# A change to a kernel

A Trainium2 kernel in raw Bass. Each change is traced through the code before it is run; then its result is given, and at the end why.

## The inputs

The reference program's inputs, by name, type and shape:

~~~text
x: float32 [2, 256, 64, 64]
L0_conv_gn_scale: float32 [256]
L0_conv_gn_bias: float32 [256]
L0_conv_w_qkv: float32 [768, 256]
L0_conv_b_qkv: float32 [768]
L0_conv_w_proj: float32 [256, 256]
L0_conv_b_proj: float32 [256]
L1_conv_bn1_g: float32 [256]
L1_conv_bn1_b: float32 [256]
L1_conv_qkv_dw: float32 [256, 1, 3, 3]
L1_conv_qkv_pw: float32 [768, 256]
L1_conv_rel_table: float32 [961, 8]
L1_conv_nq_g: float32 [8, 32]
L1_conv_nq_b: float32 [8, 32]
L1_conv_nk_g: float32 [8, 32]
L1_conv_nk_b: float32 [8, 32]
L1_conv_out_dw: float32 [256, 1, 3, 3]
L1_conv_out_pw: float32 [256, 256]
L1_conv_bn2_g: float32 [256]
L1_conv_bn2_b: float32 [256]
L1_conv_mlp_w: float32 [256, 256]
L2_conv_Wq: float32 [128, 256]
L2_conv_bq: float32 [128]
L2_conv_Wk: float32 [128, 256]
L2_conv_bk: float32 [128]
L2_conv_Wv: float32 [128, 256]
L2_conv_bv: float32 [128]
L2_conv_Wcat: float32 [1, 256]
L2_conv_Wexp: float32 [256, 128]
L2_conv_bexp: float32 [256]
L3_conv_gamma: float32 [256]
L3_conv_beta: float32 [256]
~~~

## The kernel

This version passes the check below. Parts that the changes do not touch are left out, as marked.

~~~python
from contextlib import ExitStack
import concourse.bass as bass
from concourse import mybir
F32 = mybir.dt.float32
BF16 = mybir.dt.bfloat16
U32 = mybir.dt.uint32
ALU = mybir.AluOpType
ACT = mybir.ActivationFunctionType
AX = mybir.AxisListType
ds = bass.ds
P = 128
B, C, IMG = 2, 256, 64
HW = IMG * IMG
KT = C // P
TB = 512
NTB = HW // TB
# ... lines 17 to 41 left out
SUM_SLOT, INV_SLOT = 2, 3
PROJ_SLOTS = (5, 7)
# ... lines 44 to 49 stand in the diff
HEADS1, RS = 8, 16
D1 = C // HEADS1
NKEY = RS * RS
JT = NKEY // P
REP = IMG // RS
TABLE = 2 * RS - 1
ROWS = TB // IMG
PAD = IMG + 2
TAPS = [(dy, dx) for dy in range(3) for dx in range(3)]
PE_TAPS = (4, 3)
VAR_ROWS = 64
# ... lines 61 to 77 left out
VEC, NVEC = {}, 0
# ... lines 79 to 81 left out
ARENA_WORDS = 36128
# ... lines 83 to 85 left out
def build(nc, x, w_qkv_t, w_proj_t, vectors, w1_t, w_out_t, mlp_t, k_norm, rel_table, w2_qk, w2_v_t, w2_exp_t, out):
    ctx = ExitStack()
    with ctx:
        def sb(name, shape, dt=F32):
            return ctx.enter_context(nc.sbuf_tensor(name, shape, dt))
        def sem(name):
            return ctx.enter_context(nc.semaphore(name))
        X = sb("X", [P, B, KT, HW])
        vec = sb("vec", [P, NVEC])
        ident = sb("ident", [P, P])
# ... lines 96 to 100 left out
        def col(name, k=0, n=1):
            return vec[:, VEC[name] + k:VEC[name] + k + n]
# ... lines 103 to 122 left out
        late = carver(0, ARENA_WORDS)
# ... lines 124 to 153 left out
        H = late([P, KT, PAD, PAD])
# ... lines 155 to 160 left out
        stats1 = late([P, KT, B, NTB, 6])
        mv1 = late([P, KT, 2])
        bn = late([P, 4, KT])
# ... lines 164 to 185 left out
        def carve(n, *names, **sizes):
            used[0] += n
            part = spare[:, used[0] - n:used[0]]
            return part.rearrange(f"p ({' '.join(names)}) -> p {' '.join(names)}", **sizes) if names else part
        table_words = table[:, :, :].rearrange("p h n -> p (h n)")
        w_mlp = table_words[:, 0:KT * C].rearrange("p (k c) -> p k c", k=KT)
        w2q = table_words[:, KT * C:(KT + 2) * C].rearrange("p (k c) -> p k c", k=2)
        w2v = table_words[:, (KT + 2) * C:(KT + 3) * C].rearrange("p (k c) -> p k c", k=KT)
        w2e = table_words[:, (KT + 3) * C:(KT + 4) * C]
        u_all = carve(KT * P, "k", "c", k=KT)
# ... lines 196 to 213 stand in the diff
        top_f = late([P, KT, 8])
        count = late([P, C])
        pick = carve(KT * C, "k", "c", k=KT)
        pick_t = carve(KT * C, "k", "c", k=KT)
        g3 = late([P, KT, 2, B])
        st3 = late([P, 6, KT, B])
# ... lines 220 to 222 left out
        misc = ctx.enter_context(nc.psum_tensor("misc", [P, TB], F32))
        bank = [st[0][:, 0, :], st[0][:, 1, :], st[1][:, 0, :], st[1][:, 1, :], mx[0][:, :], mx[1][:, :],
# ... lines 225 to 231 stand in the diff
        ch_mean_ready = sem("ch_mean_ready")
        group_mean_ready = sem("group_mean_ready")
# ... lines 234 to 272 left out
        early_stats = sem("early_stats")
# ... lines 274 to 284 left out
        h_ready = sem("h_ready")
        conv_part = sem("conv_part")
        conv_taken = sem("conv_taken")
        conv_step = sem("conv_step")
# ... lines 289 to 311 left out
        x_added = sem("x_added")
        mlp_in = sem("mlp_in")
        mlp_ready = sem("mlp_ready")
        mlp_added = sem("mlp_added")
        l2_a = sem("l2_a")
        l2_b = sem("l2_b")
        mix_a = sem("mix_a")
        mix_b = sem("mix_b")
        gate_ready = sem("gate_ready")
        s_relu_ready = sem("s_relu_ready")
        x3_ready = sem("x3_ready")
        sq3_ready = sem("sq3_ready")
        turned3 = sem("turned3")
        xt_ready = sem("xt_ready")
# ... lines 326 to 331 stand in the diff
        pick_ready = sem("pick_ready")
        pick_turned = sem("pick_turned")
# ... lines 334 to 338 left out
        out_ready = [sem(f"out_ready{k}") for k in range(KT)]
        stored = sem("stored")
# ... lines 341 to 349 left out
        def convs(n, i):
            return (i + n * NTB) * KT
        def dve_steps(n):
            return KT * (len(TAPS) - PE_TAPS[n % 2] - 1)
        def conv_steps(n, i):
            return i * dve_steps(n) + NTB * sum(dve_steps(c) for c in range(n))
        x_t = x.rearrange("b (k p) h w -> b p k (h w)", p=P)
        out_t = out.rearrange("b (k p) h w -> b p k (h w)", p=P)
# ... lines 358 to 368 stand in the diff
                        sp.dma_start(wproj2[half * DH:(half + 1) * DH, :, :],
                                     w_proj_t.rearrange("(h d) o -> d h o", d=DH)).then_inc(weights_loaded, 16)
            def load_weights():
                for dst, src in ((w1, w1_t), (w_out, w_out_t)):
                    sp.dma_start(dst[:, :, :], src.rearrange("(k p) o -> p k o", p=P)).then_inc(weights1_loaded, 16)
                sp.dma_start(k_gb[:, :, :], k_norm).then_inc(weights1_loaded, 16)
            def load_late_weights():
                sp.wait_ge(bias_part, B * KT)
                for dst, src in ((w_mlp, mlp_t), (w2v, w2_v_t)):
                    sp.dma_start(dst[:, :, :], src.rearrange("(k p) o -> p k o", p=P)).then_inc(weights2_loaded, 16)
                sp.dma_start(w2q[:, :, :], w2_qk).then_inc(weights2_loaded, 16)
                sp.dma_start(w2e[:, :], w2_exp_t).then_inc(weights2_loaded, 16)
            def load_table():
                for r in range(P // RS):
                    first = rel_table[:, r * TABLE:r * TABLE + BIAS_RUN]
                    src = bass.AP(first.tensor, first.offset, [[1, RS], [TABLE * TABLE, HEADS1], [1, BIAS_RUN]])
                    sp.dma_start(table[r * RS:(r + 1) * RS, :, 0:BIAS_RUN], src).then_inc(table_loaded, 16)
# ... lines 386 to 394 stand in the diff
            load_late_weights()
            store_out()
        @block.gpsimd
        def _(pool):
# ... lines 399 to 401 left out
            pool.memset(ident[:, :], 0.0).then_inc(pool_chain, 1)
# ... lines 403 to 416 left out
            def later_constants():
                pool.wait_ge(consts_ready, CONSTS)
                for n, name in enumerate(("dw1", "dw2")):
                    for k in range(KT):
                        for t in range(PE_TAPS[n]):
                            pool.tensor_scalar(diag[n][:, k, t, :], ident[:, :], col(name, k * 9 + t), 0.0,
                                               ALU.mult, ALU.add).then_inc(diag_ready, 1)
# ... lines 424 to 432 left out
                for half in range(KT):
# ... lines 434 to 436 left out
                    pool.wait_ge(pool1_chain, 3 + half)
                    pool.affine_select(out=rows, in_=rows, compare_op=ALU.is_ge, fill=0.0, base=D1 - 1,
                                       pattern=[[-1, NTB * P]], channel_multiplier=D1).then_inc(diag_ready, 1)
            pool.sem_inc(pool_sums, POOL_PAIRS)
            pool.sem_inc(pool_total_ready, 1)
            def sums(g):
                for j in range(1, POOL_PAIRS):
                    pool.wait_ge(exp_done, exps(g, j))
                    if j == 1:
                        pool.wait_ge(pool_total_ready, g + 1)
                        pool.tensor_tensor(acc_pool[:, :, :], prob[:, 0, :, :], prob[:, 1, :, :],
                                           ALU.add).then_inc(pool_sums, 2)
                    else:
                        pool.wait_ge(pool_sums, pool_summed(g, j - 1))
                        pool.tensor_tensor(acc_pool[:, :, :], acc_pool[:, :, :], prob[:, j % NBUF, :, :],
                                           ALU.add).then_inc(pool_sums, 1)
                pool.wait_ge(pool_sums, pool_summed(g, POOL_PAIRS - 1))
                pool.tensor_tensor(pool_total[:, :], acc_pool[:, 0, :], acc_pool[:, 1, :],
                                   ALU.add).then_inc(pool_total_ready, 1)
            for b in range(B):
# ... lines 457 to 460 left out
                with pool.Fori(0, NH) as h:
                    hh = h + b * NH
                    pool.wait_ge(y_added, hh * (NTB * KT) + KT)
                    pool.wait_ge(weights_loaded, 16 * 5)
# ... lines 465 to 469 left out
            pool.memset(H[:, :, :, :], 0.0).then_inc(border_ready, 1)
            later_constants()
        @block.scalar
        def _(act):
            def attention_layer():
                def prepare(hh, tail):
# ... lines 476 to 479 left out
                    for i in range(NTB):
                        cols = slice(i * TB, (i + 1) * TB)
                        act.wait_ge(qk_ready, hh * NTB + (i + 1))
                        for dst, half in ((q_hh[q, cols], q), (k_hl[k, cols], k)):
                            act.activation(dst, st[i // 2 % 2][half, i % 2, :], ACT.Identity,
                                           bias=b_head[half, 0:1]).then_inc(hi_done, 1)
# ... lines 486 to 499 left out
                def step(g, tb, tail, turn):
                    for j in range(NPAIR):
# ... lines 502 to 507 left out
                        act.activation(prob[:, j % NBUF, :, :], st[j % 2][:, :, :], ACT.Exp,
                                       scale=SCALE0).then_inc(exp_done, 1)
# ... lines 510 to 520 left out
                act.sem_inc(o_copied, 1)
                for b in range(B):
                    act.wait_ge(group_var_ready, b + 1)
                    act.activation(gn[:, 3, :], misc[:, 4:4 + KT], ACT.Sqrt, bias=eps[:, 0:1]).then_inc(sd_ready, 1)
                    prepare(b * NH, tail=False)
                    with act.Fori(0, NH - 1) as h:
# ... lines 527 to 529 left out
                    copy_out((b + 1) * NH * NTB - 1)
            def later_layers():
# ... lines 532 to 544 stand in the diff
                        n = (b * NTB + i) * KT
                        for m in range(KT):
                            act.wait_ge(q_ready, n + m + 1)
                            q_bank = bank[i % 2 * 2 + m][:, :]
                            act.activation(H[:, m, 1 + i * ROWS:1 + (i + 1) * ROWS, 1:1 + IMG],
                                           q_bank.rearrange("p (r c) -> p r c", c=IMG), ACT.Copy).then_inc(q_kept, 1)
                            if i > 0:
                                act.wait_ge(q_var_part, n - KT + m + 1)
                            act.activation(q_sq[:, m, :], q_bank, ACT.Square).then_inc(q_sq_ready, 1)
# ... lines 554 to 569 left out
                def layer1():
                    act.wait_ge(var1_ready, 1)
                    sqrt_of(bn[:, 0, :], mv1[:, :, 1], 0).then_inc(sd1_ready, 1)
# ... lines 573 to 576 left out
                        keys_and_queries(b)
                        outputs(b)
# ... lines 579 to 617 stand in the diff
            later_layers()
        @block.vector
        def _(dve):
            def attention_layer():
# ... lines 622 to 626 left out
                dve.sem_inc(mx_free, 2)
                dve.sem_inc(dve_sums, DVE_PAIRS)
                dve.sem_inc(y_added, KT)
# ... lines 630 to 632 left out
                dve.memset(k_h1[0:1, :], 1.0)
                link(dve.memset(k_h1[LO_ROW:LO_ROW + 1, :], 1.0))
# ... lines 635 to 644 stand in the diff
                        dve.wait_ge(early_stats, KT * NTB)
                    for k in range(KT):
# ... lines 647 to 655 left out
                    dve.tensor_tensor(gn[:, 4, :], gn[:, 4, :], gn[:, 1, :], ALU.add).then_inc(ch_spread_ready, 1)
# ... lines 657 to 664 left out
                    dve.tensor_tensor(b_v[:, :], misc[:, 16:16 + KT], col("b_v", 0, KT), ALU.add).then_inc(bv_ready, 1)
                    dve.wait_ge(out_bias_ready, b + 1)
                    dve.tensor_tensor(b_out[:, :], misc[:, 24:24 + KT], col("b_proj", 0, KT), ALU.add).then_inc(b_out_ready, 1)
                    dve.wait_ge(b_out_ready, b + 1)
                def prepare(hh, h, tail):
# ... lines 670 to 681 left out
                    for i in range(NTB + LAG):
# ... lines 683 to 685 left out
                        if i < NTB:
                            cols = slice(i * TB, (i + 1) * TB)
                            for dst, half, hi in ((q_lm[k, cols], q, q_hh[q, cols]), (k_hl[q, cols], k, k_hl[k, cols])):
                                dve.wait_ge(hi_done, (hh * NTB + i) * PARTS + 2)
                                dve.scalar_tensor_tensor(dst, st[i // 2 % 2][half, i % 2, :], b_head[half, 0:1], hi,
                                                         ALU.add, ALU.subtract).then_inc(lo_done, 1)
# ... lines 692 to 711 left out
                def pair_sum(g, i):
# ... lines 713 to 716 left out
                    else:
                        dve.wait_ge(dve_sums, dve_summed(g, i - 1))
                        dve.tensor_tensor(acc_dve[:, :, :], acc_dve[:, :, :], prob[:, j % NBUF, :, :],
                                          ALU.add).then_inc(dve_sums, 1)
                def all_sums(g):
                    pair_sum(g, DVE_PAIRS - 1)
                    dve.wait_ge(dve_sums, dve_summed(g, DVE_PAIRS - 1))
                    dve.tensor_tensor(total[:, :], acc_dve[:, 0, :], acc_dve[:, 1, :], ALU.add).then_inc(dve_folded, 1)
                    dve.wait_ge(dve_folded, g + 1)
                    dve.wait_ge(pool_total_ready, g + 2)
                    dve.tensor_tensor(total[:, :], total[:, :], pool_total[:, :], ALU.add).then_inc(total_ready, 1)
# ... lines 728 to 734 left out
                def add_out(g, tb, m, to):
                    dve.wait_ge(proj_ready, g * KT + (m + 1))
                    y = Y[:, m, ds(tb * TB, TB)]
                    dve.tensor_tensor(to[:, m, ds(tb * TB, TB)], misc[:, :], y, ALU.add).then_inc(y_added, 1)
# ... lines 739 to 768 left out
                def next_stats(b):
                    def f(j):
# ... lines 771 to 777 stand in the diff
                                    dve.wait_ge(layer0_done, 1)
                                    dve.bn_stats(first_stats[:, k, j - 1, :], X[:, 0, k, (j - 1) * TB:j * TB])\
                                        .then_inc(early_stats, 1)
                    return f
                for b in range(B):
                    if b == 0:
                        dve.wait_ge(weights_loaded, 16 * 5)
# ... lines 785 to 793 left out
                    dve.sem_inc(layer0_done, 1)
                    dve.wait_ge(layer0_done, b + 1)
            def later_layers():
                chain1 = [0]
                def link1(ins):
                    chain1[0] += 1
                    ins.then_inc(dve1_chain, 1)
                    dve.wait_ge(dve1_chain, chain1[0])
                def batch_stats(g, beta, n):
# ... lines 803 to 813 stand in the diff
                    last.then_inc(var1_ready, 1)
                    dve.wait_ge(var1_ready, n)
                    dve.wait_ge(sd1_ready, n)
                    link1(dve.reciprocal(bn[:, 1, :], bn[:, 0, :]))
                    link1(dve.tensor_tensor(bn[:, 2, :], bn[:, 1, :], col(g, 0, KT), ALU.mult))
                    link1(dve.tensor_tensor(bn[:, 1, :], mv1[:, :, 0], bn[:, 2, :], ALU.mult))
                    dve.tensor_tensor(bn[:, 3, :], col(beta, 0, KT), bn[:, 1, :], ALU.subtract).then_inc(affine1_ready, 1)
# ... lines 821 to 827 left out
                def convolve(n, name, after=None):
                    out_of = Z
                    def blk(i):
                        steps = conv_steps(n, i)
                        first = PE_TAPS[n % 2]
                        for t in range(first, 9):
                            dy, dx = TAPS[t]
                            for k in range(KT):
# ... lines 836 to 838 left out
                                if t == first:
                                    dve.wait_ge(conv_part, convs(n, i) + (k + 1))
# ... lines 841 to 843 left out
                                else:
                                    if t == first + 1:
                                        dve.wait_ge(conv_taken, convs(n, i) + (k + 1 + KT))
                                    else:
                                        dve.wait_ge(conv_step, steps + ((t - first - 2) * KT + k + 1))
                                    dve.scalar_tensor_tensor(dst, src, w, dst, ALU.mult, ALU.add).then_inc(conv_step, 1)
# ... lines 850 to 858 left out
                def downsample(b):
                    dve.wait_ge(conv_step, conv_steps(2 * b + 1, 0))
# ... lines 861 to 905 left out
                def keys(b):
# ... lines 907 to 934 left out
                    for m in range(KT):
                        dve.wait_ge(kk_ready, b * KT + m + 1)
                        link1(dve.tensor_tensor(kv[:, m, :], bank[6][:, m * P:(m + 1) * P], mean32[:, :], ALU.mult))
                        dve.tensor_scalar(kvg[:, m, :], kv[:, m, :], col("nq_g", m), None, ALU.mult).then_inc(kvm_ready, 1)
# ... lines 939 to 942 left out
                    for m in range(KT):
                        dve.wait_ge(bias_part, b * KT + m + 1)
                        dve.tensor_scalar(bias_v[:, m, :], bank[4 + m][:, 0:NKEY], 1.0 / D1, kv_c[:, m:m + 1],
                                          ALU.mult, ALU.add).then_inc(bias_v_ready, 1)
# ... lines 947 to 967 left out
                def add_attention(b):
                    def f(i):
                        n = (i + b * NTB) * KT
                        for m in range(KT):
                            dve.wait_ge(pw_ready, n + (m + 1))
                            xx = X[:, b, m, ds(i * TB, TB)]
                            dve.tensor_tensor(xx, bank[2 + m][:, :], xx, ALU.add).then_inc(x_added, 1)
# ... lines 975 to 990 stand in the diff
                        convolve(2 * b + 1, "dw2", add_attention(b))
                    dve.wait_ge(x_added, B * NTB * KT + KT)
                    batch_stats("bn2_g", "bn2_b", 2)
                def layer2_weights():
                    dve.wait_ge(l2_a, 1)
                    link1(dve.tensor_copy(u_col[:, :], bank[6][:, 0:KT]))
                    for k in range(KT):
                        dve.tensor_scalar(u_all[:, k, :], ones[:, :], u_col[:, k:k + 1], None, ALU.mult)
                    dve.tensor_scalar(b2all[:, 0, :], ones[:, :], col("bq"), None, ALU.mult)
                    dve.tensor_scalar(b2all[:, 1, :], ones[:, :], col("bk"), None, ALU.mult).then_inc(l2_b, 1)
                    dve.wait_ge(l2_a, 2)
                    link1(dve.tensor_copy(c2[:, 2:3], bank[6][:, 8:9]))
                    link1(dve.tensor_tensor(c2[:, 1:2], bank[6][:, 7:8], c2[:, 2:3], ALU.subtract))
# ... lines 1004 to 1035 stand in the diff
                        n = b * (HW // P) + c
                        dve.wait_ge(turned3, n + 1)
                        dve.tensor_copy(xt[:, n % 4, :], bank[2 + n % 2][:, 0:C]).then_inc(xt_ready, 1)
                def layer3():
                    dve.wait_ge(x3_ready, B * NTB * KT)
                    dve.wait_ge(sq3_ready, B * NTB * KT)
                    for q in range(2):
                        for b in range(B):
                            last = dve.tensor_reduce(tot3[:, :, q, b], sums3[:, q, b, :, :], AX.X, ALU.add)
                    last.then_inc(norm3_ready, 1)
                    dve.wait_ge(nrm3_ready, 1)
                    link1(dve.tensor_scalar(st3[:, 1, :, :], st3[:, 0, :, :], 1e-12, None, ALU.max))
                    link1(dve.reciprocal(st3[:, 0, :, :], st3[:, 1, :, :]))
# ... lines 1049 to 1054 stand in the diff
                        last.then_inc(gram_scaled, 1)
                        dve.wait_ge(gram_turned, b + 1)
                        for m in range(KT):
                            if b == 0:
                                last = dve.tensor_scalar(cos[:, m, :], bank[6 + m][:, 0:C], st3[:, 0, m, b:b + 1], None,
# ... lines 1060 to 1103 left out
                    dve.tensor_tensor(st3[:, 2, :, :], sq, st3[:, 5, :, :], ALU.subtract).then_inc(var3_ready, 1)
                    dve.wait_ge(sd3_ready, 1)
                    link1(dve.reciprocal(st3[:, 1, :, :], st3[:, 3, :, :]))
                    for k in range(KT):
                        last = dve.tensor_scalar(st3[:, 4, k, :], st3[:, 1, k, :], col("gamma", k), None, ALU.mult)
                    link1(last)
                    link1(dve.tensor_tensor(st3[:, 2, :, :], mean, st3[:, 4, :, :], ALU.mult))
                    for k in range(KT):
                        last = dve.tensor_scalar(st3[:, 5, k, :], st3[:, 2, k, :], -1.0, col("beta", k), ALU.mult, ALU.add)
# ... lines 1113 to 1127 stand in the diff
            later_layers()
        @block.tensor
        def _(pe):
            def attention_layer():
                pe.wait_ge(consts_ready, CONSTS)
                pe.wait_ge(weights_loaded, 16 * 5)
                pe.sem_inc(pv_done, NBUF)
# ... lines 1135 to 1210 left out
                def scores(g, tb, j):
                    cols = ds(tb * TB, TB)
# ... lines 1213 to 1288 left out
            def later_layers():
                def taps(n, name_i, i):
                    for k in range(KT):
# ... lines 1292 to 1297 left out
                        last.then_inc(conv_part, 1)
                def queries(b):
                    pe.wait_ge(conv_step, conv_steps(2 * b + 1, 0))
# ... lines 1301 to 1346 left out
                def outputs(b):
                    pe.wait_ge(q_rs_ready, b + 1)
                    for i in range(NTB):
                        n = (b * NTB + i) * KT
                        for m in range(KT):
                            half = slice(m * VAR_ROWS, (m + 1) * VAR_ROWS)
# ... lines 1353 to 1362 left out
                def pointwise(b, i):
                    n = (i + b * NTB) * KT
                    pe.wait_ge(conv_step, conv_steps(2 * b + 1, i) + dve_steps(1))
                    for m in range(KT):
                        pe.wait_ge(x_added, n + (m + 1))
                        for k in range(KT):
                            last = pe.matmul(bank[2 + m][:, :], w_out[:, k, m * P:(m + 1) * P], Z[:, k, ds(i * TB, TB)],
# ... lines 1370 to 1381 stand in the diff
                        pe.wait_ge(q_kept, (b + 1) * NTB * KT)
                        outputs(b)
                        pe.wait_ge(o_placed, (b + 1) * NTB * KT + KT)
                        taps(2 * b + 1, 1, 0)
                        with pe.Fori(1, NTB) as i:
# ... lines 1387 to 1389 left out
                def layer2_weights():
                    for k in range(KT):
                        pe.matmul(bank[6][:, k:k + 1], w2q[:, 0, k * P:(k + 1) * P], col("wq_c"), start=True, stop=False)
                        last = pe.matmul(bank[6][:, k:k + 1], w2q[:, 1, k * P:(k + 1) * P], col("wk_c"),
                                         start=False, stop=True)
                    last.then_inc(l2_a, 1)
                    pe.wait_ge(l2_b, 1)
                    pe.matmul(bank[6][:, 7:8], b2all[:, 0, :], col("wq_c"), start=True, stop=False)
                    pe.matmul(bank[6][:, 7:8], b2all[:, 1, :], col("wk_c"), start=False, stop=True)
                    for k in range(KT):
# ... lines 1400 to 1426 stand in the diff
                        last = pe.matmul(bank[n % 2][:, :], u_all[:, k, :], X[:, b, k, i * TB:(i + 1) * TB],
                                         start=(k == 0), stop=(k == KT - 1))
                    last.then_inc(gate_ready, 1)
                def turn(n):
                    b, c = n // (HW // P), n % (HW // P)
                    if n >= 2:
                        pe.wait_ge(xt_ready, n - 1)
                    for k in range(KT):
                        last = pe.transpose(bank[2 + n % 2][:, k * P:(k + 1) * P], X[:, b, k, c * P:(c + 1) * P], ident[:, :])
                    last.then_inc(turned3, 1)
                def gram(n):
# ... lines 1438 to 1444 stand in the diff
                def layer3():
                    pe.wait_ge(x3_ready, B * NTB * KT)
                    chunks = HW // P
                    turn(0)
                    for n in range(B * chunks):
                        if n + 1 < B * chunks:
                            turn(n + 1)
# ... lines 1452 to 1457 stand in the diff
                            for m in range(KT):
                                for k in range(KT):
                                    last = pe.transpose(bank[6 + m][:, k * P:(k + 1) * P], gram_s[:, k, m * P:(m + 1) * P],
                                                        ident[:, :])
# ... lines 1462 to 1471 left out
                                             tot3[:, d, :, :].rearrange("p q b -> p (q b)"), start=(d == 0), stop=(d == KT - 1))
                    last.then_inc(group_sums, 1)
# ... lines 1474 to 1484 stand in the diff
            later_layers()
def kernel(**inputs):
# ... lines 1487 to 1532 left out
~~~

## The check

Each version is built for the chip and then run in the instruction-level simulator with its race detector on. The run must end, and the outputs must be finite and agree with the reference within bounds. A version can fail by a data race, a semaphore race, a deadlock, NaN or inf, wrong values, a read of memory that it has not written, or a refusal by the build. The simulator fills memory that was never written with NaN and refuses most reads of bytes that still belong to an earlier tile.

## Change 1, to the kernel above

~~~diff
--- before.py
+++ after.py
@@ -44,6 +44,7 @@
 LO_ROW = 32
 PARTS = 4
 CONSTS = 6
+X_PIECES = 2
 LAG = 2
 TAIL_STAGES = 4
 assert max(PROJ_SLOTS) < TURN_SLOT
@@ -196,18 +197,18 @@
         u_col = late([P, KT])
         b2all = carve(2 * P, "k", "c", k=2)
         c2 = late([P, 4])
-        relu_h = carve(KT * TB, "k", "n", k=KT)
+        relu_h = carve(2 * KT * TB, "a", "k", "n", a=2, k=KT)
         xsum = late([P, B, KT, NTB])
         xs = late([P, B, KT])
         v_sum = late([P, B])
         mixed = late([P, B, KT])
-        s_relu = carve(TB)
+        s_relu = carve(2 * TB, "a", "n", a=2)
         sums3 = late([P, 2, B, KT, NTB])
         tot3 = late([P, KT, 2, B])
         junk = carve(TB)
         xt = carve(4 * C, "r", "c", r=4)
-        inv3 = late([P, B, KT])
         gram_s = carve(KT * C, "k", "c", k=KT)
+        gram_01 = carve(P)
         cos = carve(KT * C, "k", "c", k=KT)
         top = late([P, KT, 8])
         top_i = late([P, KT, 8], U32)
@@ -225,7 +226,7 @@
                 pvo[:, :], misc[:, :]]
         consts_ready = sem("consts_ready")
         ident_ready = sem("ident_ready")
-        x_loaded = [sem(f"x_loaded{b}") for b in range(B)]
+        x_loaded = [[[sem(f"x{b}_{k}_{piece}_loaded") for piece in range(X_PIECES)] for k in range(KT)] for b in range(B)]
         weights_loaded = sem("weights_loaded")
         pool_chain = sem("pool_chain")
         dve_chain = sem("dve_chain")
@@ -326,6 +327,8 @@
         gram_ready = sem("gram_ready")
         norm3_ready = sem("norm3_ready")
         nrm3_ready = sem("nrm3_ready")
+        gram_copied = sem("gram_copied")
+        gram_whole = sem("gram_whole")
         gram_scaled = sem("gram_scaled")
         gram_turned = sem("gram_turned")
         cos_added = sem("cos_added")
@@ -358,11 +361,13 @@
         block = ctx.enter_context(nc.Block())
         @block.sync
         def _(sp):
-            sp.dma_start(vec[:, :], vectors).then_inc(weights_loaded, 16)
             for b in range(B):
                 for k in range(KT):
-                    sp.dma_start(X[:, b, k, :], x_t[b, :, k, :]).then_inc(x_loaded[b], 16)
+                    for piece in range(X_PIECES):
+                        cols = slice(piece * HW // X_PIECES, (piece + 1) * HW // X_PIECES)
+                        sp.dma_start(X[:, b, k, cols], x_t[b, :, k, cols]).then_inc(x_loaded[b][k][piece], 16)
                 if b == 0:
+                    sp.dma_start(vec[:, :], vectors).then_inc(weights_loaded, 16)
                     sp.dma_start(wqkv[:, :, :], w_qkv_t.rearrange("(k p) o -> p k o", p=P)).then_inc(weights_loaded, 16)
                     sp.dma_start(wproj[:, :, :], w_proj_t.rearrange("(k p) o -> p k o", p=P)).then_inc(weights_loaded, 16)
                     for half in range(2):
@@ -386,9 +391,11 @@
             def store_out():
                 for b in range(B):
                     for k in range(KT):
-                        sp.wait_ge(out_ready[k], b + 1)
-                        sp.dma_start(out_t[b, :, k, :], X[:, b, k, :]).then_inc(stored, 16)
-                sp.wait_ge(stored, 16 * B * KT)
+                        for half in range(2):
+                            cols = slice(half * HW // 2, (half + 1) * HW // 2)
+                            sp.wait_ge(out_ready[k], 2 * b + half + 1)
+                            sp.dma_start(out_t[b, :, k, cols], X[:, b, k, cols]).then_inc(stored, 16)
+                sp.wait_ge(stored, 16 * B * KT * 2)
             sp.wait_ge(layer0_done, B)
             load_weights()
             load_table()
@@ -532,13 +539,16 @@
                 def sqrt_of(dst, src, e):
                     return act.activation(dst, src, ACT.Sqrt, bias=eps[:, e:e + 1])
                 def fill_h(b):
-                    if b > 0:
-                        act.wait_ge(conv_step, conv_steps(2 * b, 0))
-                        act.wait_ge(conv_part, convs(2 * b, 0))
-                    for k in range(KT):
-                        act.activation(H[:, k, 1:1 + IMG, 1:1 + IMG],
-                                       X[:, b, k, :].rearrange("p (r c) -> p r c", c=IMG), ACT.Identity,
-                                       scale=bn[:, 2, k:k + 1], bias=bn[:, 3, k:k + 1]).then_inc(h_ready, 1)
+                    last = (NTB - 1, KT - 1)
+                    for i in range(NTB):
+                        if b > 0:
+                            act.wait_ge(conv_step, conv_steps(2 * b - 1, min(i + 2, NTB)))
+                            act.wait_ge(conv_part, convs(2 * b - 1, min(i + 2, NTB)))
+                        for k in range(KT):
+                            act.activation(H[:, k, 1 + i * ROWS:1 + (i + 1) * ROWS, 1:1 + IMG],
+                                           X[:, b, k, i * TB:(i + 1) * TB].rearrange("p (r c) -> p r c", c=IMG), ACT.Identity,
+                                           scale=bn[:, 2, k:k + 1], bias=bn[:, 3, k:k + 1])\
+                                .then_inc(h_ready, 1 + KT if (i, k) == last else 1)
                 def keys_and_queries(b):
                     act.wait_ge(conv_step, conv_steps(2 * b + 1, 0))
                     for i in range(NTB):
@@ -579,39 +589,44 @@
                     act.wait_ge(var1_ready, 2)
                     sqrt_of(bn[:, 0, :], mv1[:, :, 1], 0).then_inc(sd1_ready, 1)
                 def mlp(b):
-                    with act.Fori(0, NTB) as i:
-                        n = (i + b * NTB) * KT
-                        act.wait_ge(mlp_ready, n + KT)
-                        for k in range(KT):
-                            act.activation(relu_h[:, k, :], X[:, b, k, ds(i * TB, TB)], ACT.Relu,
-                                           scale=bn[:, 2, k:k + 1], bias=bn[:, 3, k:k + 1]).then_inc(mlp_in, 1)
-                def gates(b):
                     for i in range(NTB):
                         n = b * NTB + i
-                        act.wait_ge(gate_ready, n + 1)
+                        if n >= 2:
+                            act.wait_ge(mlp_ready, (n - 1) * KT)
+                        for k in range(KT):
+                            act.activation(relu_h[:, n % 2, k, :], X[:, b, k, i * TB:(i + 1) * TB], ACT.Relu,
+                                           scale=bn[:, 2, k:k + 1], bias=bn[:, 3, k:k + 1]).then_inc(mlp_in, 1)
+                def gates():
+                    for n in range(B * NTB + 1):
+                        if n < B * NTB:
+                            act.wait_ge(gate_ready, n + 1)
+                            if n >= 2:
+                                act.wait_ge(x3_ready, (n - 1) * KT)
+                            act.activation(s_relu[:, n % 2, :], bank[n % 2][:, :], ACT.Relu, bias=c2[:, 1:2])\
+                                .then_inc(s_relu_ready, 1)
                         if n > 0:
-                            act.wait_ge(x3_ready, n * KT)
-                        act.activation(s_relu[:, :], bank[n % 2][:, :], ACT.Relu, bias=c2[:, 1:2]).then_inc(s_relu_ready, 1)
-                        for k in range(KT):
-                            act.wait_ge(x3_ready, n * KT + k + 1)
-                            if n * KT + k > 0:
-                                act.wait_ge(sq3_ready, n * KT + k)
-                            act.activation(junk[:, :], X[:, b, k, i * TB:(i + 1) * TB], ACT.Square,
-                                           accum_out=sums3[:, 1, b, k, i:i + 1]).then_inc(sq3_ready, 1)
+                            b, i = (n - 1) // NTB, (n - 1) % NTB
+                            for k in range(KT):
+                                act.wait_ge(x3_ready, (n - 1) * KT + k + 1)
+                                if n > 1 or k > 0:
+                                    act.wait_ge(sq3_ready, (n - 1) * KT + k)
+                                act.activation(junk[:, :], X[:, b, k, i * TB:(i + 1) * TB], ACT.Square,
+                                               accum_out=sums3[:, 1, b, k, i:i + 1]).then_inc(sq3_ready, 1)
                 def layer23():
                     act.wait_ge(affine1_ready, 2)
                     for b in range(B):
                         mlp(b)
-                    for b in range(B):
-                        gates(b)
+                    gates()
                     act.wait_ge(norm3_ready, 1)
                     act.activation(st3[:, 0, :, :], tot3[:, :, 1, :], ACT.Sqrt).then_inc(nrm3_ready, 1)
                     act.wait_ge(var3_ready, 1)
                     sqrt_of(st3[:, 3, :, :], st3[:, 2, :, :], 0).then_inc(sd3_ready, 1)
                     act.wait_ge(affine3_ready, 1)
                     for b in range(B):
-                        act.activation(X[:, b, 0, :], X[:, b, 0, :], ACT.Identity, scale=st3[:, 4, 0, b:b + 1],
-                                       bias=st3[:, 5, 0, b:b + 1]).then_inc(out_ready[0], 1)
+                        for half in range(2):
+                            xx = X[:, b, 0, half * HW // 2:(half + 1) * HW // 2]
+                            act.activation(xx, xx, ACT.Identity, scale=st3[:, 4, 0, b:b + 1],
+                                           bias=st3[:, 5, 0, b:b + 1]).then_inc(out_ready[0], 1)
                 layer1()
                 layer23()
             attention_layer()
@@ -635,10 +650,11 @@
                 dve.wait_ge(ident_ready, 1)
                 dve.tensor_copy(ident_bf[:, :], ident[:, :]).then_inc(consts_ready, 1)
                 def group_norm(b):
-                    dve.wait_ge(x_loaded[b], 16 * KT)
                     if b == 0:
                         for k in range(KT):
                             for i in range(NTB):
+                                if i % (NTB // X_PIECES) == 0:
+                                    dve.wait_ge(x_loaded[b][k][i // (NTB // X_PIECES)], 16)
                                 last = dve.bn_stats(stats[:, k, i, :], X[:, b, k, i * TB:(i + 1) * TB])
                             link(last)
                     else:
@@ -771,7 +787,7 @@
                         if 1 <= j <= NTB:
                             for k in range(KT):
                                 if b == 0:
-                                    dve.wait_ge(x_loaded[1], 16 * KT)
+                                    dve.wait_ge(x_loaded[1][k][(j - 1) // (NTB // X_PIECES)], 16)
                                     dve.bn_stats(stats[:, k, j - 1, :], X[:, 1, k, (j - 1) * TB:j * TB])\
                                         .then_inc(early_stats, 1)
                                 else:
@@ -803,11 +819,13 @@
                     for k in range(KT):
                         for b in range(B):
                             for i in range(NTB):
-                                if b > 0 or n > 1:
+                                if b > 0:
                                     last = dve.bn_stats(stats1[:, k, b, i, :], X[:, b, k, i * TB:(i + 1) * TB])
                         if n == 1:
                             dve.wait_ge(early_stats, 2 * KT * NTB)
                             last = dve.tensor_copy(stats1[:, k, 0, :, :], first_stats[:, k, :, :])
+                        else:
+                            dve.wait_ge(early_stats, 3 * KT * NTB)
                         link1(last)
                     for k in range(KT):
                         last = dve.bn_aggr(mv1[:, k, :], stats1[:, k, :, :, :].rearrange("p b i s -> p (b i s)"))
@@ -975,16 +993,20 @@
                     return f
                 def layer1():
                     dve.sem_inc(conv_taken, KT)
-                    dve.sem_inc(mlp_added, KT)
                     dve.sem_inc(x_added, KT)
                     dve.sem_inc(o_placed, KT)
                     batch_stats("bn1_g", "bn1_b", 1)
                     dve.wait_ge(weights1_loaded, 16 * 3)
                     centre_wq()
                     for b in range(B):
-                        dve.wait_ge(h_ready, (b + 1) * KT)
                         convolve(2 * b, "dw1")
                         downsample(b)
+                        if b > 0:
+                            dve.wait_ge(x_added, b * NTB * KT + KT)
+                            for k in range(KT):
+                                for i in range(NTB):
+                                    dve.bn_stats(stats1[:, k, b - 1, i, :], X[:, b - 1, k, i * TB:(i + 1) * TB])\
+                                        .then_inc(early_stats, 1)
                         keys(b)
                         outputs(b)
                         dve.wait_ge(o_placed, (b + 1) * NTB * KT + KT)
@@ -1004,32 +1026,34 @@
                     dve.tensor_scalar(c2[:, 0:1], col("bv"), float(HW), None, ALU.mult).then_inc(l2_b, 1)
                     dve.wait_ge(l2_b, 2)
                 def mlp(b):
-                    with dve.Fori(0, NTB) as i:
-                        n = (i + b * NTB) * KT
+                    for i in range(NTB):
+                        n = b * NTB + i
                         for m in range(KT):
-                            dve.wait_ge(mlp_ready, n + (m + 1 + KT))
-                            xx = X[:, b, m, ds(i * TB, TB)]
-                            dve.scalar_tensor_tensor(xx, bank[4 + m][:, :], col("bexp", m), xx, ALU.add, ALU.add)\
-                                .then_inc(mlp_added, 1)
-                def mixing(b):
-                    for k in range(KT):
-                        last = dve.tensor_reduce(xs[:, b, k:k + 1], X[:, b, k, :], AX.X, ALU.add)
+                            dve.wait_ge(mlp_ready, n * KT + m + 1)
+                            xx = X[:, b, m, i * TB:(i + 1) * TB]
+                            dve.scalar_tensor_tensor(xx, bank[4 + n % 2 * 2 + m][:, :], col("bexp", m), xx, ALU.add, ALU.add,
+                                                     accum_out=xsum[:, b, m, i:i + 1]).then_inc(mlp_added, 1)
+                def mixing():
+                    link1(dve.tensor_reduce(xs[:, :, :], xsum[:, :, :, :], AX.X, ALU.add))
+                    for k in range(KT):
+                        for b in range(B):
+                            last = dve.scalar_tensor_tensor(xs[:, b, k:k + 1], col("bexp", k), -float(HW),
+                                                            xs[:, b, k:k + 1], ALU.mult, ALU.add)
+                    last.then_inc(mix_a, 1)
+                    dve.wait_ge(mix_b, 1)
+                    dve.tensor_scalar(v_sum[:, :], bank[3][:, 0:B], c2[:, 0:1], None, ALU.add).then_inc(mix_a, 1)
+                    dve.wait_ge(mix_b, 2)
+                    for m in range(KT):
+                        last = dve.tensor_scalar(mixed[:, :, m], bank[3][:, 4 + m * B:4 + (m + 1) * B], 1.0 / HW, None,
+                                                 ALU.mult)
                     link1(last)
-                    for k in range(KT):
-                        last = dve.scalar_tensor_tensor(xs[:, b, k:k + 1], col("bexp", k), -float(HW), xs[:, b, k:k + 1],
-                                                        ALU.mult, ALU.add)
-                    last.then_inc(mix_a, 1)
-                    dve.wait_ge(mix_b, 2 * b + 1)
-                    dve.tensor_tensor(v_sum[:, b:b + 1], bank[7][:, 0:1], c2[:, 0:1], ALU.add).then_inc(mix_a, 1)
-                    dve.wait_ge(mix_b, 2 * b + 2)
-                    link1(dve.tensor_scalar(mixed[:, b, :], bank[7][:, 4:4 + KT], 1.0 / HW, None, ALU.mult))
                 def apply_gates(b):
                     for i in range(NTB):
                         n = b * NTB + i
                         dve.wait_ge(s_relu_ready, n + 1)
                         for k in range(KT):
                             xx = X[:, b, k, i * TB:(i + 1) * TB]
-                            dve.scalar_tensor_tensor(xx, s_relu[:, :], mixed[:, b, k:k + 1], xx, ALU.mult, ALU.add,
+                            dve.scalar_tensor_tensor(xx, s_relu[:, n % 2, :], mixed[:, b, k:k + 1], xx, ALU.mult, ALU.add,
                                                      accum_out=sums3[:, 0, b, k, i:i + 1]).then_inc(x3_ready, 1)
                 def evacuate_turned(b):
                     for c in range(HW // P):
@@ -1049,6 +1073,8 @@
                     for b in range(B):
                         evacuate_turned(b)
                         dve.wait_ge(gram_ready, b + 1)
+                        dve.tensor_copy(gram_01[:, :], bank[4][:, P:C]).then_inc(gram_copied, 1)
+                        dve.wait_ge(gram_whole, b + 1)
                         for m in range(KT):
                             last = dve.tensor_scalar(gram_s[:, m, :], bank[4 + m][:, 0:C], st3[:, 0, m, b:b + 1], None,
                                                      ALU.mult)
@@ -1113,15 +1139,17 @@
                     last.then_inc(affine3_ready, 1)
                     dve.wait_ge(affine3_ready, 1)
                     for b in range(B):
-                        dve.tensor_scalar(X[:, b, 1, :], X[:, b, 1, :], st3[:, 4, 1, b:b + 1], st3[:, 5, 1, b:b + 1],
-                                          ALU.mult, ALU.add).then_inc(out_ready[1], 1)
+                        for half in range(2):
+                            xx = X[:, b, 1, half * HW // 2:(half + 1) * HW // 2]
+                            dve.tensor_scalar(xx, xx, st3[:, 4, 1, b:b + 1], st3[:, 5, 1, b:b + 1],
+                                              ALU.mult, ALU.add).then_inc(out_ready[1], 1)
                 layer1()
                 layer2_weights()
                 for b in range(B):
                     mlp(b)
-                dve.wait_ge(mlp_added, B * NTB * KT + KT)
+                dve.wait_ge(mlp_added, B * NTB * KT)
+                mixing()
                 for b in range(B):
-                    mixing(b)
                     apply_gates(b)
                 layer3()
             attention_layer()
@@ -1370,12 +1398,11 @@
                                              start=(k == 0), stop=(k == KT - 1))
                         last.then_inc(pw_ready, 1)
                 def layer1():
-                    pe.sem_inc(mlp_ready, KT)
                     pe.wait_ge(diag_ready, CONSTS1)
                     pe.wait_ge(wq1_ready, KT)
                     for b in range(B):
-                        pe.wait_ge(h_ready, (b + 1) * KT)
                         with pe.Fori(0, NTB) as i:
+                            pe.wait_ge(h_ready, i * KT + (b * (NTB + 1) + 2) * KT)
                             taps(2 * b, 0, i)
                         queries(b)
                         keys(b)
@@ -1400,27 +1427,29 @@
                         last = pe.matmul(bank[6][:, 8:9], u_all[:, k, :], col("bexp", k), start=(k == 0), stop=(k == KT - 1))
                     last.then_inc(l2_a, 1)
                 def mlp(b):
-                    with pe.Fori(0, NTB) as i:
-                        n = (i + b * NTB) * KT
-                        pe.wait_ge(mlp_in, n + KT)
+                    for i in range(NTB):
+                        n = b * NTB + i
+                        pe.wait_ge(mlp_in, (n + 1) * KT)
+                        if n >= 2:
+                            pe.wait_ge(mlp_added, (n - 1) * KT)
                         for m in range(KT):
-                            pe.wait_ge(mlp_added, n + (m + 1))
                             for k in range(KT):
-                                last = pe.matmul(bank[4 + m][:, :], w_mlp[:, k, m * P:(m + 1) * P], relu_h[:, k, :],
-                                                 start=(k == 0), stop=(k == KT - 1))
+                                last = pe.matmul(bank[4 + n % 2 * 2 + m][:, :], w_mlp[:, k, m * P:(m + 1) * P],
+                                                 relu_h[:, n % 2, k, :], start=(k == 0), stop=(k == KT - 1))
                             last.then_inc(mlp_ready, 1)
-                def mixing(b):
-                    pe.wait_ge(mix_a, 2 * b + 1)
-                    for k in range(KT):
-                        last = pe.matmul(bank[7][:, 0:1], w2v[:, k, :], xs[:, b, k:k + 1], start=(k == 0), stop=(k == KT - 1))
+                def mixing():
+                    pe.wait_ge(mix_a, 1)
+                    for k in range(KT):
+                        last = pe.matmul(bank[3][:, 0:B], w2v[:, k, :], xs[:, :, k], start=(k == 0), stop=(k == KT - 1))
                     last.then_inc(mix_b, 1)
-                    pe.wait_ge(mix_a, 2 * b + 2)
-                    for m in range(KT):
-                        last = pe.matmul(bank[7][:, 4 + m:5 + m], w2e[:, m * P:(m + 1) * P], v_sum[:, b:b + 1],
+                    pe.wait_ge(mix_a, 2)
+                    for m in range(KT):
+                        last = pe.matmul(bank[3][:, 4 + m * B:4 + (m + 1) * B], w2e[:, m * P:(m + 1) * P], v_sum[:, :],
                                          start=True, stop=True)
                     last.then_inc(mix_b, 1)
                 def gates(b, i):
                     n = b * NTB + i
+                    pe.wait_ge(mlp_added, (n + 1) * KT)
                     if n >= 2:
                         pe.wait_ge(s_relu_ready, n - 1)
                     for k in range(KT):
@@ -1438,7 +1467,7 @@
                     b, c = n // (HW // P), n % (HW // P)
                     pe.wait_ge(xt_ready, n + 1)
                     for m in range(KT):
-                        last = pe.matmul(bank[4 + m][:, 0:C], xt[:, n % 4, m * P:(m + 1) * P], xt[:, n % 4, :],
+                        last = pe.matmul(bank[4 + m][:, m * P:C], xt[:, n % 4, m * P:(m + 1) * P], xt[:, n % 4, m * P:C],
                                          start=(c == 0), stop=(c == HW // P - 1))
                     if c == HW // P - 1:
                         last.then_inc(gram_ready, 1)
@@ -1452,6 +1481,8 @@
                         gram(n)
                         if n % chunks == chunks - 1:
                             b = n // chunks
+                            pe.wait_ge(gram_copied, b + 1)
+                            pe.transpose(bank[5][:, 0:P], gram_01[:, :], ident[:, :]).then_inc(gram_whole, 1)
                             pe.wait_ge(gram_scaled, b + 1)
                             if b > 0:
                                 pe.wait_ge(cos_added, b)
@@ -1474,11 +1505,13 @@
                 layer1()
                 pe.wait_ge(weights2_loaded, 16 * 4)
                 layer2_weights()
+                pe.wait_ge(l2_b, 2)
                 for b in range(B):
                     mlp(b)
                 for b in range(B):
-                    mixing(b)
                     for i in range(NTB):
+                        if b == 0 and i == 2:
+                            mixing()
                         gates(b, i)
                 layer3()
             attention_layer()
~~~

### Trace

1. Inventory, in diff order.
- `X_PIECES = 2` is a new constant.
- Carves: `relu_h` 1024 to 2048 words, `s_relu` 512 to 1024, `gram_01` 128 new; `inv3` leaves the late arena.
- `x_loaded` becomes 8 semaphores; `gram_copied` and `gram_whole` are new.
- SP: X loads in halves, `vec` loaded after X[0], output stored in halves.
- ACT: `fill_h` in 8 row blocks; `mlp` unrolled on two `relu_h` slots; `gates` on two `s_relu` slots with squares one step behind; final scaling in halves.
- DVE: piecewise `x_loaded` waits; batch-0 statistics of `batch_stats` 2 moved into `layer1`; the `h_ready` wait removed; `mlp` on banks 4..7 with `accum_out`; one `mixing` through bank 3; `gram_01` copy; halves.
- PE: per-block `h_ready` wait; `mlp`, `mixing`, `gates` reordered; triangular `gram` plus a transpose into bank 5; `l2_b` wait.

2. Loads. Can a reader of `vec` run early? `weights_loaded` still collects five DMAs (vec, wqkv, wproj, two halves), and the printed waits ask for `16 * 5`. For batch 0 `group_norm` waits at i=0 and i=4 for pieces 0 and 1 of each k, covering columns 0..2047 and 2048..4095. For batch 1, j=1..4 gives (j-1)//4=0 and j=5..8 gives 1. Each semaphore has one DMA and is waited at 16. `group_norm(1)` lost its X wait, but it waits `early_stats, KT * NTB` = 16, and each of those increments follows a piece wait.

3. `fill_h` against the previous convolution. Fill block i writes padded rows 1+8i..8+8i. A convolution block j reads rows 8j..8j+9, so the readers are blocks i-1, i and i+1. The wait must therefore cover i+2 blocks.
With b=1, `dve_steps(0)`=2*(9-4-1)=8 and `dve_steps(1)`=10. At i=0 the wait is `conv_steps(1, 2)` = 20+64 = 84, which is two finished blocks of conv 1. At i=3 it is 50+64 = 114, five blocks; at i=7 the min gives 8 blocks, 144. PE: `convs(1, 2)` = (2+8)*2 = 20, and at the end 32. Both reading engines are covered on every trip.

4. `h_ready`. One batch adds 15 ones and a last 1+KT=3, making 18. PE at b=0, i=0 waits for 4: fill blocks 0 and 1, both k. Block 0 reads up to row 9, the first row of fill block 1, so that suffices. i=6 waits for 16, i=7 for 18. For b=1 the base is (9+2)*2=22 = 18+4. An increment above 1 on a compute instruction also stands in `then_inc(pool_sums, 2)`.
DVE no longer waits on `h_ready`. Its taps at `t == first` wait `conv_part` to `convs(n, i) + (k + 1)`, incremented by PE after that block's `h_ready` wait, which covers the same rows and both k. The write of X by `add_attention` comes after conv 2b in full, hence after `fill_h` read X.

5. Moved statistics. In b=1 the DVE waits `x_added` for 16+2=18, which is the initial KT plus all of batch 0's adds. It then writes `stats1[:, k, 0, i]`. The old contents were read by `bn_aggr` of `batch_stats` 1, long finished before that batch's affine. `early_stats` goes 16, 32, 48, and `3 * KT * NTB` = 48. `batch_stats` 2 writes only b=1 and then aggregates all of `stats1`. The late emission of `link1(last)`, after a wait, still names the last `bn_stats`; no wait sits on its own increment before it is attached. Whether another late buffer overlays `stats1` lies in lines left out.

6. `mlp`. All initial credits are removed; do any waits still count them? ACT at n=2 waits `mlp_ready` 2, so PE has finished n=0 on slot 0; at n=15 it waits 28, n=13 done. PE waits `mlp_in` (n+1)*2 and from n=2 `mlp_added` (n-1)*2, so banks 4,5 or 6,7 were read by the DVE. The DVE waits n*2+m+1. The final wait is 32 of 32 increments.
Bank 6 at n=1 was read by `layer2_weights` on DVE; `pe.wait_ge(l2_b, 2)` follows those reads. Bank 7's layer-1 readers precede it too: DVE by its queue and waits, ACT through `sd1_ready`.
`scalar_tensor_tensor` takes one PSUM tensor and one SBUF tensor, within the Trainium skill's PSUM page limit of one PSUM tensor input. Its `accum_out` is the form already in `apply_gates`.

7. `mixing`. `xsum` has all 32 elements written before the reduction to [P,B,KT]. PE waits `mix_a` 1 and writes bank 3 columns 0:2; the DVE adds `c2[:, 0:1]` and raises `mix_a` to 2; PE writes columns 4:6 and 6:8. Does the second `start=True` damage the first? The PSUM page says that it clears bits, not data, and neither group accumulates further. `mixed[:, :, m]` receives the B columns for m, matching its index order. Bank 3 was last read for `add_attention`, before `l2_b`, and is next written by `turn(1)` after all `x3_ready`.

8. Could the gates lock up? PE runs `gates(0,0)` and `gates(0,1)` without a `s_relu_ready` wait, then `mixing`. ACT does n=0, then n=1's relu, then stops on `x3_ready` 1. The DVE supplies that after `mix_b` 2, which needs only PE's `mixing` after gates 0 and 1. At i=2 PE needs `s_relu_ready` 1, already present. ACT at n=2 waits `x3_ready` 2, so slot 0 is free. Squares at n=2, k=0 wait `sq3_ready` 2; the extra trip n=16 handles block 15. The cycle does not close. `c2[:, 1:2]` reaches ACT through `l2_b`, then `gate_ready`.

9. Gram. m=0 fills bank 4 columns 0:256, m=1 bank 5 columns 128:256. The missing block is the transpose of bank 4 columns 128:256: the DVE copies it to `gram_01`, PE transposes it into bank 5 columns 0:128, which is G10 = G01 transposed. The transpose may clear bank 5's bits, yet data stay and accumulation there has ended. Apart from that copy, DVE reads both banks only after `gram_whole`; PE restarts them only after `gram_scaled`. At n=31, `turn(32)` needs `xt_ready` 31 and `gram(31)` needs 32, all from `evacuate_turned(0)`. `gram_01` is rewritten in b=1 after `gram_whole` 1.

10. Output. `out_ready[k]` climbs to 4; SP waits 2b+half+1 = 1,2,3,4, each half written by the instruction that raises it. `stored` ends at 16*8=128, equal to `16 * B * KT * 2`.

11. Space. The carves grow by 1664 words; the printed ones come to 7296 words in all. The size of `spare` is in lines left out, so no total can be formed. No printed use of `inv3` remains.

12. Weighing. No printed place fails. The remaining doubts are the unseen `spare` bound and the overlays. The riskiest new access is the block-wise write of H while conv 1 still reads it, closed by `conv_steps(2 * b - 1, min(i + 2, NTB))` with the matching `conv_part` wait. The forecast is a pass.

Verdict before the run: it passes the check (chance of passing: 88 in 100).

### Result

The version passed the check.

## Why change 1 passed

A near version failed with a semaphore race:

~~~text
SemaphoreRace: PE (I-11029) waits for semaphore $166 h_ready >= 4, which can be met by Activation (I-2314) (incremented it to 1), Activation (I-2315) (incremented it to 2), Activation (I-2316) (incremented it to 3), Activation (I-2317) (incremented it to 4) and also by Activation (I-2314) (incremented it to 1), Activation (I-2315) (incremented it to 2), Activation (I-2330) (incremented it to 18): on hardware the wait may pass after either.
~~~

From that version to this one:

~~~diff
--- before.py
+++ after.py
@@ -540,4 +540,5 @@
                     return act.activation(dst, src, ACT.Sqrt, bias=eps[:, e:e + 1])
                 def fill_h(b):
+                    last = (NTB - 1, KT - 1)
                     for i in range(NTB):
                         if b > 0:
@@ -547,6 +548,6 @@
                             act.activation(H[:, k, 1 + i * ROWS:1 + (i + 1) * ROWS, 1:1 + IMG],
                                            X[:, b, k, i * TB:(i + 1) * TB].rearrange("p (r c) -> p r c", c=IMG), ACT.Identity,
-                                           scale=bn[:, 2, k:k + 1], bias=bn[:, 3, k:k + 1]).then_inc(h_ready, 1)
-                    act.sem_inc(h_ready, KT)
+                                           scale=bn[:, 2, k:k + 1], bias=bn[:, 3, k:k + 1])\
+                                .then_inc(h_ready, 1 + KT if (i, k) == last else 1)
                 def keys_and_queries(b):
                     act.wait_ge(conv_step, conv_steps(2 * b + 1, 0))
~~~

The place easiest to break is the surplus in `h_ready`. PE waits `i * KT + (b * (NTB + 1) + 2) * KT`: 4 at the first block, 18 at the last of batch 0. The 16 fills alone give 16, so KT more are needed.

The near version added them with `act.sem_inc(h_ready, KT)` after the fills. Its message shows the fault: I-2314 to I-2317 reach 4, but I-2314, I-2315 and I-2330 do too, since 1 + 1 + 2 = 4. I-2330, shown as taking the count to 18, is evidently that `sem_inc`. Then fill block 1 may be unwritten, although convolution block 0 reads its first row, padded row 9.

The rule is on the PSUM skill page: the sequencer waits only for prior instructions to be dispatched, while an increment attached to an engine instruction fires on completion. Here `.then_inc(h_ready, 1 + KT if (i, k) == last else 1)` ties the extra to the last activation. The same page makes the ScalarE queue strict FIFO, so 4 means four finished fills, and the count steps from 15 to 18. Whether the near version goes wrong on a chip was not run.

The trace in hindsight. The forecast was right. Step 4 decided it: it recounted 15 ones plus 3 as 18, the first wait 4, and the batch 1 base 22. Step 4 accepted the increment of 3 by pointing to `then_inc(pool_sums, 2)`; it did not say that its being attached to the activation is what keeps a wait of 4 from being met early, so the real risk was closed only in part. Steps 5 and 11 left the `stats1` overlay and the size of `spare` to omitted lines; the pass settles both for the build and the simulator.

To carry over. When a fill is split into blocks that a consumer waits for one by one, check that every increment of that semaphore, a final surplus included, is attached to the engine instruction whose completion it stands for, or comes from a separate `sem_inc` that is ordered, for each wait that does not count it, after that wait or after the increments that the wait counts.
